# A change to a kernel

A Trainium2 kernel in raw Bass. Each change is traced through the code before it is run; then its result is given, and at the end why.

## The kernel

This version passes the check below. Parts that the changes do not touch are left out, as marked.

~~~python
import concourse.bass as bass
from concourse import mybir
from contextlib import ExitStack
F32 = mybir.dt.float32
F16 = mybir.dt.float16
BF16 = mybir.dt.bfloat16
I32 = mybir.dt.int32
U32 = mybir.dt.uint32
ALU = mybir.AluOpType
ACT = mybir.ActivationFunctionType
AX = mybir.AxisListType
P = 128
D = 128
BATCH, SEQ = 4, 1024
TOK = BATCH * SEQ
NT = TOK // P
CH = 512
NCH = TOK // CH
TPC = CH // P
DMA = 16
BLANK = 8
NOWHERE = 65536
ROW = D + 2
class Stage:
    def __init__(self, nc, name):
        self.nc, self.name, self.stack, self.sems = nc, name, ExitStack(), []
# ... lines 27 to 33 left out
    def sb(self, name, shape, dt=F32):
        return self.stack.enter_context(self.nc.sbuf_tensor(f"{self.name}_{name}", shape, dt))
    def ps(self, name, shape, dt=F32):
        return self.stack.enter_context(self.nc.psum_tensor(f"{self.name}_{name}", shape, dt))
    def sem(self, name):
        self.sems.append(self.nc.alloc_semaphore(f"{self.name}_{name}"))
        return self.sems[-1]
# ... lines 41 to 43 left out
    def __init__(self, eng, sem):
        self.eng, self.sem, self.n = eng, sem, 0
# ... lines 46 to 55 left out
        cleared, made = st.sem("cleared"), st.sem("made")
# ... lines 57 to 64 left out
def layernorm_stage(nc, ident, x_d, x, xn, xnT):
    NG = 4
# ... lines 67 to 71 left out
        loaded = [st.sem(f"loaded{g}") for g in range(NG)]
# ... lines 73 to 119 left out
def wide_attention_stage(nc, ident, xnT, w_q, w_k, w_v, o_d, sums_d, inv_d, max_d, w_d):
    HD = 64
    heads = P // HD
    groups = w_q.shape[1] // P
    KT = SEQ // P
    NC = SEQ // CH
# ... lines 126 to 135 left out
    PARTS = ((0, 0), (0, 1), (1, 0))
# ... lines 137 to 140 left out
    OUT_PARTS = {(1, 4): 0, (1, 5): 1, (1, 6): 2, (1, 7): 3}
# ... lines 142 to 144 left out
    BLK = 32
    BLOCKS = P // BLK
    assert w_q.shape[1] == SEQ and NC == 2 and heads == 2 and NI % 2 == 0 and UPC == NPROB
    with Stage(nc, "attn0") as st:
# ... lines 149 to 159 left out
        w_in = prob[:].rearrange("p n h q -> p (n h q)")[:, 0:3 * SEQ].rearrange("p (n e) -> p n e", n=3)
# ... lines 161 to 172 left out
        in_loaded, shift_in = ([st.sem(f"{n}{s}") for s in range(2)] for n in ("in_loaded", "shift_in"))
        shift_out = st.sem("shift_out")
# ... lines 175 to 183 left out
        def inputs():
            tokens = [(xnT[:, b * SEQ:(b + 1) * SEQ], [x[:, b * SEQ:(b + 1) * SEQ] for x in x_all], X_SCALE) for b in range(BATCH)]
            return tokens[:1] + [(w_in[:, n, :], [part[:, n, :] for part in w_all], W_SCALE) for n in range(3)] + tokens[1:]
# ... lines 187 to 254 left out
        def _(pool):
# ... lines 256 to 279 left out
            def normalise(i, slot, part):
# ... lines 281 to 283 left out
                width = NC * CH // len(OUT_PARTS)
# ... lines 285 to 291 left out
        def _(pe):
# ... lines 293 to 358 left out
            def body(i, slot, first, final):
                def beside(u):
# ... lines 361 to 463 left out
        def _(dve):
# ... lines 465 to 469 left out
            def merge(i, c):
                dve.wait_ge(maxed, U * i + (c + 1) * PER_HALF)
                tiles = slice(c * TPC, (c + 1) * TPC)
# ... lines 473 to 488 left out
            def body(i, slot, first, final):
                def beside(u):
# ... lines 491 to 514 left out
            for n, (src, parts, scale) in enumerate(inputs()):
                dve.wait_ge(all_hi, n + 1)
                V.scalar_tensor_tensor(out=parts[1], in0=src, scalar=scale, in1=parts[0], op0=ALU.mult, op1=ALU.subtract
# ... lines 518 to 520 left out
            dve.wait_ge(consts, 4)
            for m in range(U - LEAD):
                maximum(0, m)
                if m == PER_HALF - 1:
                    merge(0, 0)
                elif m == PER_HALF:
# ... lines 527 to 544 stand in the diff
    TILES = U * PAIR
    NPROB = 4 * HG
    RING = 3
# ... lines 548 to 550 left out
    BLK = 32
    BEHIND = 2
    LOOPS = (NI - 2) // 2
    SENDS = 2 * NT // NI
# ... lines 555 to 562 stand in the diff
        out = st.sb("out", [P, NQ, CH])
        job = beside(st)
# ... lines 565 to 577 stand in the diff
        def item_beside(i, slot, k):
            return (i + 1, 1 - slot, k - LEAD) if k >= LEAD else (i, slot, k - LEAD + U)
        def iterations(eng, body):
            body(0, 0, True, False)
            with eng.Fori(0, LOOPS) as j:
                body(2 * j + 1, 1, False, False)
                body(2 * j + 2, 0, False, False)
# ... lines 585 to 605 stand in the diff
                    sp.dma_start(max_d[slot, c].rearrange("a (j q) -> a j q", j=BLOCKS)[:, j, :],
                                 nmaxT[j * BLK:j * BLK + HG * TPC, c, :]).then_inc(shift_out, DMA)
                sp.wait_ge(shift_out, DMA * BLOCKS * (NQ * i + c + 1))
                for n in range(PAIR):
                    row = n * ROWS + STACK
                    sp.dma_start(qe[row:row + 1, slot, :, c * CH:(c + 1) * CH],
                                 max_d[slot, c].rearrange("(a m n t) q -> n a m (t q)", a=1, m=NP, n=PAIR)[n]).then_inc(shift_in[slot], DMA)
            def store(i, half):
                b, g = i // NG, i % NG
                sp.wait_ge(read_out, NQ * i + half + 1)
                for first, count, dst in ((0, R, o_d), (R, 1, l_d)):
                    for h in range(HG):
                        sp.dma_start(dst.rearrange("(g h r) t -> h g r t", h=HG, r=count)[
                                         h, bass.ds(g, 1), :, bass.ds(b * SEQ + half * CH, CH)].rearrange("a r t -> (a r) t"),
                                     out[h * COL + first:h * COL + first + count, half, :]).then_inc(stored[half], DMA)
            def body(i, slot, first, final, aside):
# ... lines 622 to 631 stand in the diff
                aside()
# ... lines 633 to 645 stand in the diff
                body(2 * j + 2, 0, False, False, lambda: job.clear(sp, j))
            body(NI - 1, 1, False, True, lambda: job.clear(sp, LOOPS))
            store(NI - 1, 1)
            for half in range(NQ):
# ... lines 650 to 656 stand in the diff
                nc.gpsimd.memset(out[:, half, 0:1], 0.0).then_inc(stored[half], 1)
            def hold(n):
                pool.wait_ge(scored, U * (n // SENDS) + LEAD + n % SENDS * (U - LEAD) // SENDS)
            job.run(pool, nc, hold)
        @block.tensor
        def _(pe):
            mm = nc.tensor.matmul
            def look(i, slot, m, first):
                c, pair, t, half = m // HALF_ITEMS, m // KT % NP, m // HALF_ITEMS * TPC + m % KT // 2, m % 2
                if m == 0:
                    pe.wait_ge(loaded[slot], DMA * LOADS * (i // 2 + 1))
# ... lines 668 to 674 left out
            def scores(i, slot, k, first):
                s, pair = divmod(k, NP)
                c, t = divmod(s, KT)
                if s % KT == 0 and pair == 0:
                    pe.wait_ge(shift_in[slot], DMA * SHIFTS * (NQ * (i // 2) + c + 1))
                if not (first and k < 1):
                    pe.wait_ge(exped, TILES * i + max(PAIR * k - RING + PAIR, 0))
# ... lines 682 to 686 left out
            def weigh(i, slot, w, first):
                s, p = divmod(w, NP)
                c, t = divmod(s, KT)
                if p == 0:
                    pe.wait_ge(exped, TILES * i + HG * (s + 1))
                if w == 0:
                    pe.wait_ge(v_loaded[slot], DMA * HG * (i // 2 + 1))
                if t == 0 and p == 0 and not (first and c == 0):
                    pe.wait_ge(read_out, NQ * i + c)
                cols = slice(p * COLS, (p + 1) * COLS)
# ... lines 697 to 716 left out
        def _(act):
            def read(i, half):
                act.wait_ge(weighed, U * i + (half + 1) * KT * NP)
                act.wait_ge(stored[half], 1 + DMA * STORES * i)
                nc.scalar.activation(out[:, half, :], acc[:], ACT.Copy).then_inc(read_out, 1)
            def body(i, slot, first, final):
                for k in range(U):
                    act.wait_ge(scored, U * i + k + 1)
                    if k % NP == 0 and not (first and PAIR * k < NPROB):
                        act.wait_ge(weighed, U * i + k + NP - NP * NPROB // HG)
# ... lines 727 to 736 left out
        def _(dve):
# ... lines 738 to 743 left out
            def merge(i, c, any_before):
                tiles = slice(c * TPC, (c + 1) * TPC)
# ... lines 746 to 749 left out
                if any_before:
                    dve.wait_ge(shift_out, DMA * BLOCKS * (NQ * (i - 1) + c + 1))
                V.transpose(nmaxT[:, c, :], nmax[:, c, :]).then_inc(max_ready, 1)
            def body(i, slot, first, final):
                for k in range(U):
# ... lines 755 to 757 left out
                    maximum(n, m)
                    if m == U - 1:
# ... lines 760 to 770 stand in the diff
                    merge(0, 0, False)
            iterations(dve, body)
def broadcast_rows(vec, n=P):
    return vec.partition_broadcast(n)
def output_projection(nc, name, o_d, sums_d, scale, w, bias, residual, s, beside=None):
    KH = o_d.shape[0] // P
    with Stage(nc, name) as st:
# ... lines 778 to 780 left out
        sums = st.sb("sums", [P, 2, KH, CH]) if sums_d is not None else None
# ... lines 782 to 784 left out
        consts, inverted, divided = (st.sem(n) for n in ("consts", "inverted", "divided"))
# ... lines 786 to 799 left out
        def _(sp):
            if job:
                job.load(sp)
            sp.dma_start(wt[:], w.rearrange("(k p) d -> p k d", p=P)).then_inc(consts, DMA)
            sp.dma_start(bias_b[:], broadcast_rows(bias)).then_inc(consts, DMA)
            def load(i, slot, first):
                if not first:
                    sp.wait_ge(projected, i - 1)
                sp.dma_start(o[:, slot, :, :], o_d.rearrange("(k p) t -> p k t", p=P)[:, :, bass.ds(i * CH, CH)]
                             ).then_inc(o_loaded[slot], DMA)
                if sums_d is not None:
                    sp.dma_start(sums[:, slot, :, :], sums_d.rearrange("(k p) t -> p k t", p=P)[:, :, bass.ds(i * CH, CH)]
                                 ).then_inc(o_loaded[slot], DMA)
# ... lines 813 to 854 left out
def project_and_route_stage(nc, ident, o_d, w, bias, s, xnT, router, router_bias, cT_d, beside, gated):
    KH = o_d.shape[0] // P
    E = 32
    PARTS = 3
    with Stage(nc, "out0") as st:
# ... lines 860 to 865 left out
        parts = st.sb("parts", [P, NT, PARTS, E], BF16)
# ... lines 867 to 870 left out
        before = st.sb("before", [P, 8, 8])
# ... lines 872 to 879 left out
        consts, projected, biased, summed = (st.sem(n) for n in ("consts", "projected", "biased", "summed"))
        o_loaded = [st.sem(f"o_loaded{n}") for n in range(2)]
        names = ("router_in", "made", "table_stored", "w_turned", "w_ready", "logits", "route_step", "scored", "parts_ready", "b_turned", "b_copied")
        (router_in, made, stored, w_turned, w_ready, logits, route_step, scored, parts_ready, b_turned, b_copied) = (st.sem(n) for n in names)
# ... lines 884 to 947 left out
        def _(dve):
# ... lines 949 to 999 left out
            def weights():
# ... lines 1001 to 1044 left out
def combine_stage(nc, name, ident, x, s, s_norm, f_d, f_turned, f_norm, x_out, xn_d, xnT):
    NG = 4
# ... lines 1047 to 1051 left out
    with Stage(nc, name) as st:
# ... lines 1053 to 1060 left out
        consts, dve_step, f_tp = st.sem("consts"), st.sem("dve_step"), st.sem("f_tp")
        loaded = [st.sem(f"loaded{g}") for g in range(NG)]
# ... lines 1063 to 1065 left out
        turned, evacuated, stored = (st.sem(n) for n in ("turned", "evacuated", "stored"))
# ... lines 1067 to 1231 left out
    LOADS = 6
    def __init__(self, ctx, nc, weights):
        self.HT = 17
        self.weights = weights
        self.raw = ctx.enter_context(nc.sbuf_tensor("gated_raw", [P, 3, self.HT, P], F32))
    def load(self, sp, loaded):
        w_gate, w_up, w_down, sh_gate, sh_up, sh_down = self.weights
        for n, (src, sh) in enumerate(((w_gate, sh_gate), (w_up, sh_up), (w_down, sh_down))):
            own = self.raw[:, n, 0:self.HT - 1, :]
            if n < 2:
                sp.dma_start(own, src.rearrange("(k e) i h -> (e i) k h", e=2)).then_inc(loaded, DMA)
            else:
                sp.dma_start(own.rearrange("h k (e i) -> h (k e) i", e=2), src.rearrange("e h i -> h e i")).then_inc(loaded, DMA)
            sp.dma_start(self.raw[:, n, self.HT - 1, :], sh).then_inc(loaded, DMA)
def gated_experts_stage(nc, ident, xnT, cT_d, gated, fT):
    E = 32
    HT = 17
# ... lines 1249 to 1251 left out
    PARTS = ((0, 0), (0, 1), (1, 0))
# ... lines 1253 to 1434 left out
class ExpertWeights:
    LOADS = 1
    def __init__(self, ctx, nc, name, weights_d):
        self.weights_d = weights_d
        E, _, F = weights_d[0].shape
        self.w2 = ctx.enter_context(nc.sbuf_tensor(f"{name}_w2", [P, E * F], F32))
    def load(self, sp, loaded):
        w2_d = self.weights_d[2]
        sp.dma_start(self.w2[:].rearrange("p (k d) -> p k d", d=D), w2_d.rearrange("e (k p) d -> p (e k) d", p=P)).then_inc(loaded, DMA)
# ... lines 1444 to 1448 left out
class RowScatter:
    def __init__(self, st, held, send_d, share_d, xs_d, weights, blank_d=None):
        self.held, self.send_d, self.share_d, self.xs_d, self.weights, self.blank_d = held, send_d, share_d, xs_d, weights, blank_d
        self.share = st.sb("share", [P, 2, NT])
        self.send = st.sb("send", [P, 2, NT], I32)
        self.rows = st.sb("sent_rows", [P, NT, ROW])
        self.loaded, self.sent, self.weights_in = st.sem("send_loaded"), st.sem("sent"), st.sem("weights_in")
        self.copied, self.numbered = st.sem("rows_copied"), st.sem("numbered")
        if blank_d is not None:
            self.blank, self.blank_made, self.blanked = st.sb("blank", [P, BLANK * D]), st.sem("blank_made"), st.sem("blanked")
            self.experts, self.clears = weights.weights_d[0].shape[0], blank_d.shape[0] // (P * BLANK)
    def load(self, sp):
        sp.dma_start(self.send[:], self.send_d[:]).then_inc(self.loaded, DMA)
        sp.dma_start(self.share[:], self.share_d[:]).then_inc(self.loaded, DMA)
# ... lines 1463 to 1493 left out
class DividedProjection:
    AT = 4
    ROUNDS = NT // AT
    def __init__(self, st, nc, o_d, sums_d, inv_d, scale, w, bias, s):
        self.nc, self.o_d, self.sums_d, self.inv_d, self.scale, self.w, self.bias, self.s = nc, o_d, sums_d, inv_d, scale, w, bias, s
        self.heads = sums_d.shape[0]
        assert TOK == P // self.heads * CH
        self.o, self.inv, self.sums = st.sb("attn_o", [P, TOK]), st.sb("attn_inv", [P, NCH, CH]), st.sb("attn_sums", [P, CH])
        self.wt, self.bias_b = st.sb("attn_wt", [P, D]), st.sb("attn_bias", [P, D])
        self.w_in, self.sums_in, self.inv_out, self.o_in, self.inverted, self.scaled, self.divided, self.projected, self.summed = (
            st.sem(n) for n in ("w_in", "sums_in", "inv_out", "o_in", "inverted", "scaled", "divided", "proj_done", "proj_summed"))
        self.inv_in = [st.sem(f"inv_in{n}") for n in range(NCH)]
    def pieces(self, a):
        return a.rearrange("h (n t) -> (h n) t", n=P // self.heads)
    def tiles(self, r):
        return range(r * self.AT, (r + 1) * self.AT)
    def load(self, sp):
        sp.dma_start(self.sums[:], self.pieces(self.sums_d)).then_inc(self.sums_in, DMA)
        sp.dma_start(self.wt[:], self.w).then_inc(self.w_in, DMA)
        sp.dma_start(self.bias_b[:], broadcast_rows(self.bias)).then_inc(self.w_in, DMA)
        sp.dma_start(self.o[:], self.o_d[:]).then_inc(self.o_in, DMA)
# ... lines 1515 to 1522 left out
        V = self.nc.vector
# ... lines 1524 to 1546 left out
def sorted_experts_stage(nc, name, ident, blocks, xs_d, expert_d, weights, y_d, beside=None):
# ... lines 1548 to 1550 left out
    UNROLL = 4
    NL = blocks // UNROLL
    assert blocks % UNROLL == 0 and NL >= 3
    with Stage(nc, name) as st:
# ... lines 1555 to 1568 left out
        (consts, x_turned, x_copied, projected, gelu_done, summed, b2_ready, y_ready, b1_turned, b1_ready) = (st.sem(n) for n in names)
        stored, kept = st.sem("stored"), st.sem("kept")
        loaded, w1_in = ([st.sem(f"{n}{u}") for u in range(UNROLL)] for n in ("loaded", "w1_in"))
# ... lines 1572 to 1625 left out
        def _(pool):
# ... lines 1627 to 1629 left out
            def send(n):
# ... lines 1631 to 1687 left out
        def _(act):
# ... lines 1689 to 1693 left out
            def body(n, u, first, final):
# ... lines 1695 to 1699 left out
                for k in range(FT):
                    own = slice(k * P, (k + 1) * P)
                    nc.scalar.activation(hidT[:, s, own], up[:, s, own], ACT.Gelu, bias=b1[:, bass.ds(e * FT + k, 1)]).then_inc(gelu_done, 1)
# ... lines 1703 to 1709 left out
        def _(dve):
            V = nc.vector
            def finish(n, s):
# ... lines 1713 to 1715 left out
                V.tensor_scalar(b2_share[:, s, :], b2[:, bass.ds(e * D, D)], share, None, ALU.mult).then_inc(b2_ready, 1)
# ... lines 1717 to 1737 left out
                iterations(dve, with_division, attention)
            else:
                iterations(dve, body)
# ... lines 1741 to 1753 stand in the diff
        part = [st.sb(f"part{n}", [P, 2, TOK], BF16) for n in range(3)]
        v = st.sb("v", [P, NT, D])
        zero = st.sb("zero", [P, blocks // NZ, ROW])
        wr, bias_b = st.sb("wr", [P, E]), st.sb("bias_b", [P, E])
        full = [P, NT, E]
        four = [P, NT, E, E]
        score, shifted, mask, hot, weight, rank, place, place2 = (
            st.sb(n, full) for n in ("score", "shifted", "mask", "hot", "weight", "rank", "place", "place2"))
        pair, pair2 = st.sb("pair", four), st.sb("pair2", four)
        before = st.sb("before", [P, E, E])
        earlier, ones = st.sb("earlier", [P, P]), st.sb("ones", [P, P])
        red = st.sb("red", [P, NT])
        count, room, start, end = (st.sb(n, [P, E]) for n in ("count", "room", "start", "end"))
        begun = st.sb("begun", [P, E, NT])
        spread = st.sb("spread", [P, E, E])
        slot, wsel = st.sb("slot", [P, 2, NT]), st.sb("wsel", [P, 2, NT])
        send_i = st.sb("send_i", [P, 2, NT], I32)
        first_i, first = st.sb("first_i", [P, blocks], I32), st.sb("first", [P, blocks])
        past, owner, owner_i = st.sb("past", [1, blocks, E]), st.sb("owner", [1, blocks]), st.sb("owner_i", [1, blocks], I32)
# ... lines 1773 to 1780 stand in the diff
            st.sem(n) for n in names)
        block = st.block()
        @block.sync
        def _(sp):
            sp.dma_start(wq[:], w_qkv).then_inc(w_in, DMA)
            for j in range(2):
                sp.dma_start(b_col[:, j:j + 1], column(b_qkv[j * D:(j + 1) * D])).then_inc(consts, DMA)
            sp.dma_start(bv_b[:], broadcast_rows(b_qkv[2 * D:3 * D])).then_inc(consts, DMA)
            sp.dma_start(wr[:], w).then_inc(router_in, DMA)
            sp.dma_start(bias_b[:], broadcast_rows(bias)).then_inc(router_in, DMA)
# ... lines 1791 to 1811 stand in the diff
            pool.wait_ge(zero_made, 1)
            nc.gpsimd.iota(zero[:, :, D:D + 1].bitcast(I32), [[0, blocks // NZ], [0, 1]], base=NOWHERE, channel_multiplier=0
                           ).then_inc(zero_made, 1)
            nc.gpsimd.memset(before[:], 1.0).then_inc(built, 1)
            nc.gpsimd.memset(earlier[:], 1.0).then_inc(built, 1)
            nc.gpsimd.memset(ones[:], 1.0).then_inc(built, 1)
            nc.gpsimd.iota(first_i[:], [[P, blocks]], base=0, channel_multiplier=0).then_inc(built, 1)
            pool.wait_ge(built, 4)
            nc.gpsimd.affine_select(out=before[:], in_=before[:], compare_op=ALU.is_ge, fill=0.0, base=-1,
# ... lines 1821 to 1826 stand in the diff
            pool.wait_ge(maps_stored, 3 * DMA)
        @block.tensor
        def _(pe):
            mm = nc.tensor.matmul
            def fill(n):
                c, j = divmod(n, 3)
                if n >= SLOTS:
                    c_old, j_old = divmod(n - SLOTS, 3)
                    if j_old < 2:
                        pe.wait_ge(high, 2 * c_old + j_old + 1)
                        pe.wait_ge(rested, 2 * c_old + j_old + 1)
                    else:
                        pe.wait_ge(v_ready, c_old + 1)
                if j < 2:
                    last = mm(ps[:, n % SLOTS, :], wq[:, j * D:(j + 1) * D], xnT[:, c * CH:(c + 1) * CH], start=True, stop=True)
                else:
                    for t in range(TPC):
                        last = mm(ps[:, n % SLOTS, t * P:(t + 1) * P], xnT[:, (c * TPC + t) * P:(c * TPC + t + 1) * P],
                                  wq[:, 2 * D:3 * D], start=True, stop=True)
                last.then_inc(filled, 1)
# ... lines 1847 to 1851 left out
            def count():
                pe.wait_ge(built, 6)
# ... lines 1854 to 1857 left out
            pe.wait_ge(w_in, DMA)
            for n in range(3):
                fill(n)
            pe.wait_ge(router_in, 2 * DMA)
            for h in range(4):
                score_tiles(h)
                fill(3 + h)
            for n in range(7, N):
                if n == 14:
                    count()
                fill(n)
        @block.scalar
        def _(act):
            def first_part(m):
                c, j = divmod(m, 2)
                act.wait_ge(filled, 3 * c + j + 1)
                nc.scalar.activation(part[0][:, j, c * CH:(c + 1) * CH], ps[:, (3 * c + j) % SLOTS, :], ACT.Identity, bias=b_col[:, j:j + 1]
                                     ).then_inc(high, 1)
            def second_part(m):
                c, j = divmod(m, 2)
                act.wait_ge(rested, m + 1)
                nc.scalar.activation(part[1][:, j, c * CH:(c + 1) * CH], rest[:, j, :], ACT.Copy).then_inc(middle, 1)
            act.wait_ge(consts, 3 * DMA)
            first_part(0)
            for m in range(2 * NCH):
                if m + 1 < 2 * NCH:
                    first_part(m + 1)
# ... lines 1885 to 1889 left out
        def _(dve):
# ... lines 1891 to 1897 left out
            def remainder(m):
                c, j = divmod(m, 2)
                dve.wait_ge(high, m + 1)
                if m >= 2:
                    dve.wait_ge(low, m - 1)
                V.scalar_tensor_tensor(out=rest[:, j, :], in0=ps[:, (3 * c + j) % SLOTS, :], scalar=b_col[:, j:j + 1],
                                       in1=part[0][:, j, c * CH:(c + 1) * CH], op0=ALU.add, op1=ALU.subtract).then_inc(rested, 1)
            def third_part(m):
                c, j = divmod(m, 2)
                cols = slice(c * CH, (c + 1) * CH)
                dve.wait_ge(middle, m + 1)
                V.tensor_tensor(part[2][:, j, cols], rest[:, j, :], part[1][:, j, cols], ALU.subtract).then_inc(low, 1)
            def values(c):
                dve.wait_ge(filled, 3 * c + 3)
                V.tensor_tensor(v[:, c * TPC:(c + 1) * TPC, :], ps[:, (3 * c + 2) % SLOTS, :].rearrange("p (t e) -> p t e", t=TPC),
                                bv_b[:].unsqueeze(1).to_broadcast([P, TPC, D]), ALU.add).then_inc(v_ready, 1)
            def scores():
                dve.wait_ge(router_in, 2 * DMA)
                dve.wait_ge(logits, 1)
                link(V.tensor_tensor(score[:], lg[:], per_expert(bias_b), ALU.add))
                link(V.reduce_max(red[:], score[:], AX.X))
                V.tensor_tensor(shifted[:], score[:], per_tok(red), ALU.subtract).then_inc(shifted_ready, 1)
            def softmax():
                dve.wait_ge(built, 6)
# ... lines 1922 to 1936 left out
            def weights():
# ... lines 1938 to 2012 left out
class SsmPowers:
    LOG = SEQ.bit_length() - 1
    KEPT = 5
    def __init__(self, st, A_r, A_i, B_r, B_i, C_r, C_i, kept_d):
        self.vecs, self.kept_d = (A_r, A_i, B_r, B_i, C_r, C_i), kept_d
        self.par, self.cols = st.sb("par", [P, 6]), st.sb("cols", [P, 13])
        self.turns, self.turn_tmp = st.sb("turns", [P, 3, self.LOG]), st.sb("turn_tmp", [P, 3])
        self.kept = st.sb("kept", [P, self.KEPT, SEQ])
        self.tmp, self.tmp2 = st.sb("tmp", [P, SEQ]), st.sb("tmp2", [P, SEQ])
        self.par_in, self.step, self.squared, self.rooted, self.finished, self.stored = (
            st.sem(n) for n in ("par_in", "step", "squared", "rooted", "finished", "stored"))
        self.based, self.turn_step, self.turned, self.doubled = (st.sem(n) for n in ("based", "turn_step", "turned", "doubled"))
    def load(self, sp):
        for n, vec in enumerate(self.vecs):
            sp.dma_start(self.par[:, n:n + 1], column(vec)).then_inc(self.par_in, DMA)
# ... lines 2028 to 2038 left out
        self.dve, self.V, self.link = dve, nc.vector, Chain(dve, self.step)
        V, link = self.V, self.link
# ... lines 2041 to 2083 left out
    def to_unit(self, done=None):
# ... lines 2085 to 2089 left out
        last = self.V.tensor_tensor(self.sn, self.sn, self.t, ALU.mult)
# ... lines 2091 to 2119 left out
        V, link, n = self.V, self.link, 1 << k
# ... lines 2121 to 2125 left out
        link(V.scalar_tensor_tensor(out=Er[:, n:2 * n], in0=Ei[:, 0:n], scalar=nsn, in1=tmp[:, 0:n], op0=ALU.mult, op1=ALU.add))
        last = V.scalar_tensor_tensor(out=Ei[:, n:2 * n], in0=Er[:, 0:n], scalar=sn, in1=tmp2[:, 0:n], op0=ALU.mult, op1=ALU.add)
# ... lines 2128 to 2133 left out
        V, link, tmp, tmp2 = self.V, self.link, self.tmp, self.tmp2
        Er, Ei, Wr, Wi = (self.kept[:, n, :] for n in range(4))
        link(V.tensor_scalar(tmp[:], Er, self.wr, None, ALU.mult))
        link(V.scalar_tensor_tensor(out=Wr, in0=Ei, scalar=self.nwi, in1=tmp[:], op0=ALU.mult, op1=ALU.add))
        link(V.tensor_scalar(tmp2[:], Ei, self.wr, None, ALU.mult))
        V.scalar_tensor_tensor(out=Wi, in0=Er, scalar=self.wi, in1=tmp2[:], op0=ALU.mult, op1=ALU.add).then_inc(self.finished, 1)
def combine_and_send_stage(nc, ident, x, s, f_d, f_norm, xnT, w, bias, blocks, xs_d, expert_d, weights, powers_d, skip):
    NG = 4
# ... lines 2142 to 2148 left out
    with Stage(nc, "mix1") as st:
# ... lines 2150 to 2160 left out
        before = st.sb("before", [P, E, E])
# ... lines 2162 to 2166 left out
        slot, kept_pick = st.sb("slot", [P, 2, GT]), st.sb("kept_pick", [P, 2, GT])
        send = st.sb("send", [P, 2, NT], I32)
        owner = st.sb("owner", [1, E, blocks // E], I32)
# ... lines 2170 to 2175 left out
        loaded = [st.sem(f"loaded{g}") for g in range(NG)]
# ... lines 2177 to 2182 left out
        (made, zero_made, zeroed, owner_made, owner_stored, logits, shifted_ready, exped, mask_ready, counted, maps_ready, sent, weights_in) = (
            st.sem(n) for n in names)
# ... lines 2185 to 2477 left out
    LOADS = 13
    def __init__(self, ctx, nc, index_b, index_t, sg_w, sg_b, eg_w, eg_b, exp_bias, ew1, eb1, ew2, eb2, ew3, eb3, ln_g, ln_b):
        sb = lambda n, shape, dt=F32: ctx.enter_context(nc.sbuf_tensor(f"chosen_{n}", shape, dt))
        self.M, E, H = index_b.shape[0] // P, 8, 64
        M, F, FT = self.M, E * H, E * H // P
        self.index_b, self.index_t = index_b, index_t
        self.ib, self.it, self.row = (sb(n, [P, M], I32) for n in ("ib", "it", "row"))
        self.fb, self.ft, self.neg = (sb(n, [P, M]) for n in ("fb", "ft", "neg"))
        self.x = sb("x", [P, M, D])
        self.raw = sb("raw", [P, 3, FT, P])
        self.gr, self.gbias, self.xbias = sb("gr", [E + 1, D]), sb("gbias", [1, E + 1]), sb("xbias", [P, E])
        self.b12, self.b3 = sb("b12", [1, 2, F]), sb("b3", [E, D])
        self.gamma, self.beta = sb("gamma", [P, H]), sb("beta", [P, H])
        one = lambda v: v.rearrange("(a n) -> a n", a=1)
        self.pairs = ((self.raw[:, 0, :, :], ew1.rearrange("(k e) h d -> (e h) k d", e=2)),
                      (self.raw[:, 1, :, :], ew2.rearrange("(k e) h d -> (e h) k d", e=2)),
                      (self.raw[:, 2, :, :].rearrange("d k (e h) -> d (k e) h", e=2), ew3.rearrange("e d h -> d e h")),
                      (self.gr[0:E, :], eg_w), (self.gr[E:E + 1, :], sg_w), (self.gbias[:, 0:E], one(eg_b)), (self.gbias[:, E:E + 1], one(sg_b)),
                      (self.xbias[:], broadcast_rows(exp_bias)), (self.b12[:, 0, :], one(eb1.rearrange("e h -> (e h)"))),
                      (self.b12[:, 1, :], one(eb2.rearrange("e h -> (e h)"))), (self.b3[:], eb3),
                      (self.gamma[:], broadcast_rows(ln_g)), (self.beta[:], broadcast_rows(ln_b)))
    def load(self, sp, index_in, inputs_in):
        for m in range(self.M):
            for dst, src in ((self.ib, self.index_b), (self.it, self.index_t)):
                sp.dma_start(dst[:, m:m + 1], column(src[m * P:(m + 1) * P])).then_inc(index_in, DMA)
        for dst, src in self.pairs:
            sp.dma_start(dst, src).then_inc(inputs_in, DMA)
# ... lines 2505 to 2509 left out
        link(V.scalar_tensor_tensor(out=self.fb[:], in0=self.fb[:], scalar=float(SEQ), in1=self.ft[:], op0=ALU.mult, op1=ALU.add))
        V.tensor_copy(self.row[:], self.fb[:]).then_inc(row_ready, 1)
    def at(self, m):
        return bass.IndirectOffsetOnAxis(ap=self.row[:, m:m + 1].bitcast(U32), axis=0)
def linear_and_shared_stage(nc, ident, xnT, Wq, bq, Wk, bk, Wv, bv, Wg, bg, Wo, bo, s, sw1, sb1, sw2, sb2, sw3, sb3, ln_g, ln_b, f_d, chosen, xn_d):
    DH = 256
    HALF = DH // P
# ... lines 2517 to 2520 left out
    with Stage(nc, "linattn") as st:
        wq, wk, wg, wo = st.sb("wq", [P, DH]), st.sb("wk", [P, DH]), st.sb("wg", [P, DH]), st.sb("wo", [P, HALF, D])
        wkv = st.sb("wkv", [P, 2 * DH])
        b_col = st.sb("b_col", [P, 2, HALF])
# ... lines 2525 to 2549 left out
        late = st.ps("late", [P, TPC, P])
# ... lines 2551 to 2565 left out
            def load(ready, *pairs):
                for dst, src in pairs:
                    sp.dma_start(dst, src).then_inc(ready, DMA)
# ... lines 2569 to 2711 left out
        def _(act):
            def take_qk(n, p, base):
                act.wait_ge(filled, base + p + 1)
                nc.scalar.activation(qkT[:, n % 2, p // 2, p % 2, :], piece[:, p % 2, :], ACT.Identity,
                                     bias=b_col[:, p // 2, p % 2:p % 2 + 1]).then_inc(emptied, 1)
# ... lines 2717 to 2725 left out
            def copy_group(g):
                act.wait_ge(z_turned, g + 1)
                nc.scalar.activation(zT[0:H, :], late[0:H, :, :].rearrange("h t p -> h (t p)"), ACT.Identity, scale=affine[:, 0:1],
                                     bias=affine[:, 1:2]).then_inc(z_copied, 1)
# ... lines 2730 to 2871 left out
        before = st.sb("before", [P, E, E])
# ... lines 2873 to 3015 left out
def recurrent_block_kernel(nc, a, out):
    def scratch(name, shape, dt=F32):
        return nc.dram_tensor(name, shape, dt).ap()
    def inputs(prefix, names):
        return [a[prefix + n] for n in names.split()]
# ... lines 3021 to 3023 left out
    BLOCKS = 2 * TOK // P + 8
    sorted_x, picked = scratch("sorted_x", [BLOCKS * P, ROW]), [scratch(f"picked{n}", [2 * TOK, D]) for n in range(2)]
    send = scratch("send", [P, 2, NT], I32)
    pick_weight, owner = scratch("pick_weight", [P, 2, NT]), scratch("owner", [1, BLOCKS], I32)
    with ExitStack() as ctx:
        ident = ctx.enter_context(nc.sbuf_tensor("identity", [P, P], F32))
        xnT = ctx.enter_context(nc.sbuf_tensor("xnT", [P, TOK], F32))
        x, s = (ctx.enter_context(nc.sbuf_tensor(n, [P, NT, D], F32)) for n in ("x", "s"))
        make_identity(nc, ident)
        def sorted_experts(layer, blocks, weights, beside=None):
            sorted_experts_stage(nc, f"experts{layer}", ident, blocks, sorted_x[0:blocks * P, :], owner[:, 0:blocks], weights,
                                 picked[layer - 1], beside)
        layernorm_stage(nc, ident, a["L0_attn_x"].rearrange("b t d -> (b t) d"), x, s, xnT)
        o0 = scratch("o0", [8, P, TOK])
        wide_attention_stage(nc, ident, xnT, *inputs("L0_attn_", "w_q w_k w_v"), o0, scratch("sums0", [2, 4, CH]),
                             scratch("inv0", [2, 4, CH]), scratch("max0", [2, 2, 8, P], BF16), scratch("w0", [2, P, 3, SEQ], F16))
        powers = scratch("powers", [P, SsmPowers.KEPT, SEQ])
        with ExitStack() as held:
            gated = GatedInputs(held, nc, inputs("L0_ffn_", "w_gate w_up w_down sh_gate sh_up sh_down"))
            project_and_route_stage(nc, ident, o0.rearrange("g r t -> (g r) t"), a["L0_attn_w_proj"], a["L0_attn_b_proj"], s, xnT,
                                    a["L0_ffn_gate_w"], a["L0_ffn_gate_bias"], cT,
                                    lambda st: SsmPowers(st, *inputs("L2_attn_", "A_real A_imag B_real B_imag C_real C_imag"), powers), gated)
            fT = held.enter_context(nc.sbuf_tensor("fT", [P, TOK], F32))
            gated_experts_stage(nc, ident, xnT, cT, gated, fT)
# ... lines 3048 to 3059 stand in the diff
        ROOM = 5 * TOK // 4 // P
        with ExitStack() as held:
            weights = ExpertWeights(held, nc, "experts2", inputs("L2_ffn_", "w1 b1 w2 b2"))
            combine_and_send_stage(nc, ident, x, s, picked[0], (a["L1_ffn_gamma"], a["L1_ffn_beta"], 1e-5), xnT,
                                   *inputs("L2_ffn_", "w_router b_router"), ROOM, sorted_x[0:ROOM * P, :], owner[:, 0:ROOM], weights, powers,
                                   a["L2_attn_D"])
            sorted_experts(2, ROOM, weights)
        combine_stage(nc, "mix2", ident, x, s, None, picked[1], False, None, None, xn, xnT)
        with ExitStack() as held:
            chosen = RoutedInputs(held, nc, *inputs(
# ... lines 3070 to 3088 left out
~~~

## The check

Each version is built for the chip and then run in the instruction-level simulator with its race detector on. The run must end, and the outputs must be finite and agree with the reference within bounds. A version can fail by a data race, a semaphore race, a deadlock, NaN or inf, wrong values, a read of memory that it has not written, or a refusal by the build. The simulator fills memory that was never written with NaN and refuses most reads of bytes that still belong to an earlier tile.

## Change 1, to the kernel above

~~~diff
--- before.py
+++ after.py
@@ -527,18 +527,48 @@
                     turn(0, 0, False)
             iterations(dve, body)
             invert(NI - 1)
-def narrow_attention_stage(nc, ident, q_d, k_d, v_d, o_d, l_d, max_d, beside):
-    HEADS, R = 16, 8
-    HG = 4
-    PAIR = 2
-    NP = HG // PAIR
-    COL = P // HG
-    NG = HEADS // HG
+class NarrowInputs:
+    HEADS, R, HG, PAIR = 16, 8, 4, 2
+    NP, COL, NG, ROWS = HG // PAIR, P // HG, HEADS // HG, P // PAIR
     Q_PARTS, K_PARTS = (0, 0, 1, 1, 0, 2), (0, 1, 0, 1, 2, 0)
-    STACK = len(Q_PARTS) * R
-    ROWS = P // PAIR
+    KT = SEQ // P
+    LOADS = 2 * len(Q_PARTS) * PAIR
+    FIRST_STORES = 2 * 3 + NG
+    STORES = (BATCH - 1) * FIRST_STORES
+    def __init__(self, ctx, nc, q_d, k_d, v_d):
+        self.nc, self.q_d, self.k_d, self.v_d = nc, q_d, k_d, v_d
+        sb = lambda name, shape, dt: ctx.enter_context(nc.sbuf_tensor(f"narrow_{name}", shape, dt))
+        self.qe, self.ke = (sb(n, [P, 2, self.NP, SEQ], BF16) for n in ("qe", "ke"))
+        self.v = sb("v", [P, 2, self.KT, self.HG, self.COL], F32)
+        sem = lambda name: nc.alloc_semaphore(f"narrow_{name}")
+        self.loaded, self.v_loaded = ([sem(f"{n}{s}") for s in range(2)] for n in ("loaded", "v_loaded"))
+        self.filled, self.first_stored, self.stored = sem("filled"), sem("first_stored"), sem("inputs_stored")
+        self.sems = [*self.loaded, *self.v_loaded, self.filled, self.first_stored, self.stored]
+    def fill(self, pool):
+        for n in range(self.PAIR):
+            row = n * self.ROWS + self.ROWS // 2
+            self.nc.gpsimd.memset(self.ke[row:row + self.ROWS // 2, :, :, :], 1.0).then_inc(self.filled, 1)
+            pool.wait_ge(self.filled, n + 1)
+        self.nc.gpsimd.memset(self.v[:], 1.0).then_inc(self.filled, 1)
+    def load(self, sp, i, slot):
+        b, g, count = i // self.NG, i % self.NG, self.HG * self.R
+        for dst, src, order in ((self.qe, self.q_d, self.Q_PARTS), (self.ke, self.k_d, self.K_PARTS)):
+            for blk, part in enumerate(order):
+                parts = src[part][bass.ds(g * count, count), bass.ds(b * SEQ, SEQ)].rearrange("(m n r) t -> n r m t", n=self.PAIR, r=self.R)
+                for n in range(self.PAIR):
+                    row = n * self.ROWS + blk * self.R
+                    sp.dma_start(dst[row:row + self.R, slot, :, :], parts[n]).then_inc(self.loaded[slot], DMA)
+    def load_v(self, sp, i, slot):
+        b, g = i // self.NG, i % self.NG
+        for h in range(self.HG):
+            sp.dma_start(self.v[:, slot, :, h, 0:self.R],
+                         self.v_d[bass.ds(g, 1), bass.ds(b * SEQ, SEQ), h * self.R:(h + 1) * self.R].rearrange("a (t p) e -> p (a t) e", p=P)
+                         ).then_inc(self.v_loaded[slot], DMA)
+def narrow_attention_stage(nc, inputs, o_d, l_d, max_d, beside):
+    R, HG, PAIR, NP, COL, NG, KT = (inputs.R, inputs.HG, inputs.PAIR, inputs.NP, inputs.COL, inputs.NG, inputs.KT)
+    STACK = len(inputs.Q_PARTS) * R
+    ROWS = inputs.ROWS
     NI = BATCH * NG
-    KT = SEQ // P
     NQ = SEQ // CH
     STEPS = NQ * KT
     U = STEPS * NP
@@ -555,8 +585,8 @@
     COLS = CH // NP
     assert LOOPS + 1 == 8 and NI % 2 == 0 and NP == 2 and NQ == 2 and TILES % NPROB == 0 and HG * TPC <= BLK
     with Stage(nc, "attn1") as st:
-        qe, ke = st.sb("qe", [P, 2, NP, SEQ], BF16), st.sb("ke", [P, 2, NP, SEQ], BF16)
-        v = st.sb("v", [P, 2, KT, HG, COL])
+        qe, ke, v, loaded, v_loaded, LOADS = inputs.qe, inputs.ke, inputs.v, inputs.loaded, inputs.v_loaded, inputs.LOADS
+        st.sems.extend(inputs.sems)
         prob = st.sb("prob", [P, NPROB, CH])
         half_max = st.sb("half_max", [P, 2, HG, KT])
         nmax, nmaxT = st.sb("nmax", [P, NQ, BLK], BF16), st.sb("nmaxT", [P, NQ, BLK], BF16)
@@ -565,13 +595,12 @@
         peek = st.ps("peek", [P, NPEEK, PAIR, CH])
         score = st.ps("score", [P, RING, CH])
         acc = st.ps("acc", [P, CH])
-        loaded, v_loaded, shift_in = ([st.sem(f"{n}{s}") for s in range(2)] for n in ("loaded", "v_loaded", "shift_in"))
-        shift_out, cleared, ones_made = st.sem("shift_out"), st.sem("cleared"), st.sem("ones_made")
+        shift_in = [st.sem(f"shift_in{s}") for s in range(2)]
+        shift_out, cleared = st.sem("shift_out"), st.sem("cleared")
         stored = [st.sem(f"stored{half}") for half in range(NQ)]
         peeked, maxed, merged, max_ready, scored, exped, weighed, read_out = (
             st.sem(n) for n in ("peeked", "maxed", "merged", "max_ready", "scored", "exped", "weighed", "read_out"))
         block = st.block()
-        LOADS = 2 * len(Q_PARTS) * PAIR
         SHIFTS = PAIR
         STORES = 2 * HG
         BLOCKS = P // BLK
@@ -585,21 +614,6 @@
             body(NI - 1, 1, False, True)
         @block.sync
         def _(sp):
-            def load(i, slot, first=False):
-                b, g = i // NG, i % NG
-                for dst, src, order in ((qe, q_d, Q_PARTS), (ke, k_d, K_PARTS)):
-                    if first and dst is ke:
-                        sp.wait_ge(ones_made, 2 * PAIR)
-                    for blk, part in enumerate(order):
-                        parts = src[part][bass.ds(g * HG * R, HG * R), bass.ds(b * SEQ, SEQ)].rearrange("(m n r) t -> n r m t", n=PAIR, r=R)
-                        for n in range(PAIR):
-                            sp.dma_start(dst[n * ROWS + blk * R:n * ROWS + (blk + 1) * R, slot, :, :], parts[n]).then_inc(loaded[slot], DMA)
-            def load_v(i, slot):
-                b, g = i // NG, i % NG
-                for h in range(HG):
-                    sp.dma_start(v[:, slot, :, h, 0:R],
-                                 v_d[bass.ds(g, 1), bass.ds(b * SEQ, SEQ), h * R:(h + 1) * R].rearrange("a (t p) e -> p (a t) e", p=P)
-                                 ).then_inc(v_loaded[slot], DMA)
             def shift(i, slot, c):
                 sp.wait_ge(max_ready, NQ * i + c + 1)
                 for j in range(BLOCKS):
@@ -622,10 +636,10 @@
                 if not final:
                     if not first:
                         sp.wait_ge(scored, U * i)
-                    load(i + 1, 1 - slot)
+                    inputs.load(sp, i + 1, 1 - slot)
                     if not first:
                         sp.wait_ge(weighed, U * i)
-                    load_v(i + 1, 1 - slot)
+                    inputs.load_v(sp, i + 1, 1 - slot)
                 shift(i, slot, 1)
                 if not first:
                     store(i - 1, 1)
@@ -633,13 +647,11 @@
                 store(i, 0)
                 if not final:
                     shift(i + 1, 1 - slot, 0)
-            load(0, 0, True)
-            sp.wait_ge(cleared, 1)
-            load_v(0, 0)
-            sp.wait_ge(cleared, 3)
+            sp.wait_ge(cleared, 2)
             job.load(sp)
             shift(0, 0, 0)
             sp.wait_ge(job.blank_made, 1)
+            sp.wait_ge(inputs.stored, DMA * inputs.STORES)
             body(0, 0, True, False, lambda: job.load_expert(sp, LOOPS))
             with sp.Fori(0, LOOPS) as j:
                 body(2 * j + 1, 1, False, False, lambda: job.load_expert(sp, j))
@@ -650,7 +662,6 @@
                 sp.wait_ge(stored[half], 1 + DMA * STORES * NI)
         @block.gpsimd
         def _(pool):
-            nc.gpsimd.memset(v[:], 1.0).then_inc(cleared, 1)
             for c in range(NQ):
                 nc.gpsimd.memset(nmax[:, c, :], 0.0).then_inc(cleared, 1)
             for half in range(NQ):
@@ -760,11 +771,7 @@
                         merge(n, 1, not first)
                     elif m == HALF_ITEMS - 1:
                         merge(n, 0, True)
-            for n in range(PAIR):
-                for slot in range(2):
-                    row = n * ROWS + ROWS // 2
-                    V.memset(ke[row:row + ROWS // 2, slot, :, :], 1.0).then_inc(ones_made, 1)
-            dve.wait_ge(cleared, 3)
+            dve.wait_ge(cleared, 2)
             for m in range(U - LEAD):
                 maximum(0, m)
                 if m == HALF_ITEMS - 1:
@@ -1741,13 +1748,14 @@
             finish(blocks - 1, 1)
 def column(vec):
     return vec.rearrange("(p a) -> p a", a=1)
-def dispatch_and_project_stage(nc, xnT, w, bias, blocks, xs_d, send_d, weight_d, expert_d, w_qkv, b_qkv, q_d, k_d, v_d):
+def dispatch_and_project_stage(nc, xnT, w, bias, blocks, xs_d, send_d, weight_d, expert_d, w_qkv, b_qkv, later):
     HEADS, HD, GROUP = 16, 8, 4
     CPB = SEQ // CH
     N = 3 * NCH
     SLOTS = 4
     E = 8
     NZ = 4
+    q_d, k_d, v_d = later.q_d, later.k_d, later.v_d
     with Stage(nc, "proj1") as st:
         wq, b_col, bv_b = st.sb("wq", [P, 3 * D]), st.sb("b_col", [P, 2]), st.sb("bv_b", [P, D])
         rest = st.sb("rest", [P, 2, CH])
@@ -1773,8 +1781,8 @@
         ps = st.ps("ps", [P, SLOTS, CH])
         lg = st.ps("lg", [P, NT, E])
         ranked, tallied = st.ps("ranked", [P, 2, NT, E]), st.ps("tallied", [P, 2, NT, E])
-        names = ("w_in", "consts", "filled", "high", "rested", "middle", "low", "v_ready", "stored")
-        w_in, consts, filled, high, rested, middle, low, v_ready, stored = (st.sem(n) for n in names)
+        names = ("w_in", "consts", "filled", "high", "rested", "middle", "low", "v_ready")
+        w_in, consts, filled, high, rested, middle, low, v_ready = (st.sem(n) for n in names)
         names = ("router_in", "built", "zero_made", "zeroed", "logits", "shifted_ready", "exped", "route_step", "mask_ready", "counted",
                  "maps_ready", "maps_stored")
         (router_in, built, zero_made, zeroed, logits, shifted_ready, exped, route_step, mask_ready, counted, maps_ready, maps_stored) = (
@@ -1791,21 +1799,23 @@
             sp.wait_ge(zero_made, 2)
             for n in range(NZ):
                 sp.dma_start(xs_d.rearrange("(n p r) d -> n p (r d)", n=NZ, p=P)[n], zero[:].rearrange("p r d -> p (r d)")).then_inc(zeroed, DMA)
-            n = 0
             for b in range(BATCH):
+                stored = later.stored if b else later.first_stored
                 cols = slice(b * SEQ, (b + 1) * SEQ)
                 for j, dst in enumerate((q_d, k_d)):
                     sp.wait_ge(low, 2 * CPB * (b + 1) - 1 + j)
                     for which in range(3):
                         sp.dma_start(dst[which][:, cols], part[which][:, j, cols]).then_inc(stored, DMA)
-                        n += 1
                 sp.wait_ge(v_ready, CPB * (b + 1))
                 for g in range(HEADS // GROUP):
                     sp.dma_start(v_d[g, cols, :].rearrange("(t p) e -> p t e", p=P),
                                  v[:, b * SEQ // P:(b + 1) * SEQ // P, g * GROUP * HD:(g + 1) * GROUP * HD]).then_inc(stored, DMA)
-                    n += 1
+                if b == 1:
+                    sp.wait_ge(later.first_stored, DMA * later.FIRST_STORES)
+                    sp.wait_ge(later.filled, later.PAIR + 1)
+                    later.load(sp, 0, 0)
+                    later.load_v(sp, 0, 0)
             sp.wait_ge(zeroed, NZ * DMA)
-            sp.wait_ge(stored, DMA * n)
         @block.gpsimd
         def _(pool):
             nc.gpsimd.memset(zero[:], 0.0).then_inc(zero_made, 1)
@@ -1821,6 +1831,8 @@
                                     pattern=[[1, E], [-1, E]], channel_multiplier=0).then_inc(built, 1)
             nc.gpsimd.affine_select(out=earlier[:], in_=earlier[:], compare_op=ALU.is_ge, fill=0.0, base=-1,
                                     pattern=[[1, P]], channel_multiplier=-1).then_inc(built, 1)
+            pool.wait_ge(built, 6)
+            later.fill(pool)
             for n, (dst, src) in enumerate(((send_d, send_i), (weight_d, wsel), (expert_d, owner_i))):
                 pool.wait_ge(maps_ready, n + 1)
                 pool.dma_start(dst[:], src[:]).then_inc(maps_stored, DMA)
@@ -3048,12 +3060,14 @@
             combine_stage(nc, "mix0", ident, x, s, (a["L0_attn_ln_gamma"], a["L0_attn_ln_beta"], 1e-6), fT, True, None, None, None, xnT)
         q1, k1 = scratch("q1", [3, P, TOK], BF16), scratch("k1", [3, P, TOK], BF16)
         v1, o1, sums1 = scratch("v1", [4, TOK, 32]), scratch("o1", [P, TOK]), scratch("sums1", [16, TOK])
-        dispatch_and_project_stage(nc, xnT, *inputs("L1_ffn_", "Wg bg"), BLOCKS, sorted_x, send, pick_weight, owner,
-                                   a["L1_attn_W_qkv"], a["L1_attn_b_qkv"], q1, k1, v1)
         with ExitStack() as held:
             weights = ExpertWeights(held, nc, "experts1", inputs("L1_ffn_", "W1 b1 W2 b2"))
-            narrow_attention_stage(nc, ident, q1, k1, v1, o1, sums1, scratch("max1", [2, 2, 16, P], BF16),
-                                   lambda st: RowScatter(st, s, send, pick_weight, sorted_x, weights, picked[1]))
+            with ExitStack() as narrow:
+                first = NarrowInputs(narrow, nc, q1, k1, v1)
+                dispatch_and_project_stage(nc, xnT, *inputs("L1_ffn_", "Wg bg"), BLOCKS, sorted_x, send, pick_weight, owner,
+                                           a["L1_attn_W_qkv"], a["L1_attn_b_qkv"], first)
+                narrow_attention_stage(nc, first, o1, sums1, scratch("max1", [2, 2, 16, P], BF16),
+                                       lambda st: RowScatter(st, s, send, pick_weight, sorted_x, weights, picked[1]))
             inv1 = scratch("inv1", [16, TOK])
             sorted_experts(1, BLOCKS, weights, lambda st: DividedProjection(st, nc, o1, sums1, inv1, D ** -0.5, a["L1_attn_W_out"],
                                                                             a["L1_attn_b_out"], s))
~~~

### Trace

1. The hunks in order.
 - `NarrowInputs` now owns `qe`, `ke`, `v`, `loaded`, `v_loaded`, `filled`, `first_stored` and `stored`, plus the fill and load methods.
 - `narrow_attention_stage` borrows these and extends `st.sems`.
 - Its allocation list loses `qe`, `ke`, `v`, and its semaphores lose `ones_made`.
 - The local `load` and `load_v` go, and `body` calls the methods.
 - The first loads leave attn1. `cleared` is waited at 2, and `inputs.stored` is waited before `body(0, ...)`.
 - The Pool memset of `v` and the Vector memsets of `ke` go.
 - proj1 takes `later`, splits its store semaphore, issues the first loads at b == 1, and drops the closing wait on `stored`.
 - Pool in proj1 runs `later.fill`.
 - The caller allocates `weights` and the narrow inputs around proj1.

2. Constants. NP = 2, COL = 32, NG = 4, ROWS = 64. LOADS = 2·6·2 = 24, which equals two tensors × six blocks × two halves in `load`. One batch stores 2·3 + 4 = 10 DMAs, so FIRST_STORES = 10. Batches 1 to 3 give 30 = STORES. The class body uses names defined above each line and has no comprehension over class names. The counts agree.

3. Are the ones placed before data lands on them? `fill` writes `ke` rows 32:64 and 96:128, both slots, then all of `v`. The loads write rows 0:48 and 64:112, so rows 32:48 and 96:112 overlap. `filled` goes 1, 2, 3, and SP waits for PAIR + 1 = 3 before `later.load(sp, 0, 0)`. `pool.wait_ge(self.filled, n + 1)` stands after each `ke` memset, so 3 covers all three. Slot 1 is first loaded in attn1, later on the same SP program. Row 48, which meets the shift row of `qe`, stays 1.0. Memset is legal for Pool on SBUF in both dtypes.

4. Can the fill deadlock proj1? Pool waits `built` at 6: four from three memsets and an iota, two from the selects. None depends on SP's later stores. SP at b == 1 waits for ten first stores already issued, and for Pool, which reaches the fill before `maps_ready`. Nothing circular appears.

5. Do the early loads read finished DRAM? i = 0 has b = 0, g = 0: `q_d`, `k_d` columns 0:1024 and `v_d[0, 0:1024]`. These are batch 0's stores, on `first_stored`, waited at 160. Stores of batches 2 and 3 touch other columns. In attn1, i = 1 loads after `sp.wait_ge(inputs.stored, DMA * inputs.STORES)`, 480. i = 4, the first of b = 1, comes later still. DRAM read-after-write is covered.

6. Consumer counts. `pe.wait_ge(loaded[slot], DMA * LOADS * (i // 2 + 1))` expects 384 for i = 0 on slot 0; the 24 loads issued in proj1 give it. `v_loaded[0]` gets 4·16 = 64, as `weigh` expects. These semaphores are not in proj1's `st.sems`, so a clear of that list would spare them. They join attn1's list, after whose use every count has been waited. The `cleared` count is now two `nmax` memsets, and both SP and Vector wait for 2.

7. Space. Identity, xnT, x and s take 512 + 3·16384 = 49664 bytes. The narrow inputs take 8192·3 = 24576. proj1 takes 71688 up to and including `v`, and the rest (`zero` 9360, eight `full` 8192, two pairs 16384, small ones) brings it to about 112728. That is 186968 plus `w2`. At F = 512 and E = 8 `w2` is 16384, total 203352 under about 212,800. F is not printed, so this remains a modest uncertainty.

8. What did the removed `sp.wait_ge(stored, DMA * n)` hold? It covered DRAM content and also the source buffers of the stores: `part[which][:, j, cols]` and proj1's `v`, which are `st.sb` allocations on that stage's stack. The new proj1 waits only for `first_stored` (batch 0) and `zeroed`. Stores of batches 1, 2 and 3, 30 DMAs, may still be reading `part` and `v` at stage end. Does `zeroed` imply them? It belongs to earlier DMAs. `maps_stored` belongs to Pool's DMAs. The Trainium skill's DMA page says that completion is not FIFO per issuing engine and that only the full semaphore count shows a transfer finished, so neither wait covers these reads.

9. Are those bytes reused before `inputs.stored` is met? Both stages open on the same stack level, above the narrow inputs. Offsets from that base in proj1, ignoring padding: `wq` 0:1536, `b_col`, `bv_b` to 2056, `rest` to 6152, `part0` 6152:22536, `part1` 22536:38920, `part2` 38920:55304, `v` 55304:71688. In attn1: `prob` with NPROB = 16 is 0:32768, `half_max` to 33024, `nmax` and `nmaxT` to 33280, `out` to 37376, then the job's `share`, `send`, `rows`, `blank`. So `prob` covers all of `part0`, including batch 3 at j = 0 (6152 + 6144 = 12296:14344), and much of `part1`.

10. Who orders the writes? Pool's first instruction in attn1, `nc.gpsimd.memset(nmax[:, c, :], 0.0)`, has no wait in front. `nmax` at 33024 is 2296 bytes into `part1`'s j = 1 half (base 30728), within batch 1 columns (2048:4096), whose store is counted on `later.stored` and unwaited. The `out` memsets at 33280 and 35328 fall in the same half, batches 1 and 2. SP runs `job.load(sp)` and `shift(0, 0, 0)` before the `inputs.stored` wait. ScalarE's exponentials into `prob` need `scored`, which needs `shift_in`, released by that earlier shift. Only SP ever waits for `inputs.stored`, so Pool and ScalarE have no edge from the store reads.

11. Could the stage boundary close it? The `Stage` exit, lines 27 to 33, is left out. An engine barrier would order instructions issued on the engines, not the completion of SP's unwaited stores. The DMA page states that the completion semaphore is the ordering a kernel author has. In the printed lines nothing waits on it there.

12. Weighing. The fill, load counts, DRAM ordering and deadlock checks close. Space has an unknown F but looks sufficient. The unordered reuse is structural: DMA reads of `part` from proj1 against attn1 writes to the same SBUF bytes, starting with the `nmax` memset. It exists on every schedule as a missing edge, even if the transfers happen to finish in time. The forecast is that the race detector reports a write-after-read on SBUF at the start of attn1.

Verdict before the run: it fails with a data race (chance of passing: 15 in 100).

### Result

The version failed with a data race.

~~~text
RaceCondition: Single-core race (core 0)
WRITE(attn1_nmax) without proper synchronization with prior op READ(proj1_part1) that updates narrow_inputs_stored to 80, but this WRITE only waited on narrow_inputs_stored >= 0 since its last clear or decrement (269 increments before that are not counted). The prior op is SDMA packets on HWDGE queue of SP (qSPDynamicHW) engines 0,1,2,3,4,5,6,7,8,9,10,11,12,13,14,15 (#866 on engine 0).
Prior Instruction I-7235 :  SP DMACopy out=[dt.bfloat16@k1_set+525312:[[4096, 128], [1, 1024]]] in=[dt.bfloat16@proj1_part1_set+5120:[[8192, 128], [1, 1024]]] queue=qSPDynamicHW mode=Copy oob_is_err=True cce_op=AluOpType.bypass single_packet=False ant_dge_precooked=True  update:S[narrow_inputs_stored]+=16
Current Instruction I-8330 :  PL Memset out=[dt.bfloat16@attn1_nmax_set:[[64, 128], [1, 32]]] mode=Const constant=0  update:S[attn1_cleared]++1
~~~

## Trying a fix

Steps 8 to 10 found it. The `k1` store of `proj1_part1` at offset 5120 is batch 1, j = 1; it raises `narrow_inputs_stored` to 80, while Pool's `attn1_nmax` memset waited for 0. SP needs the full 480 before proj1 closes, which covers every reuse at once.

~~~diff
--- before.py
+++ after.py
@@ -1817,4 +1817,5 @@
                     later.load_v(sp, 0, 0)
             sp.wait_ge(zeroed, NZ * DMA)
+            sp.wait_ge(later.stored, DMA * later.STORES)
         @block.gpsimd
         def _(pool):
~~~

The 30 stores of batches 1 to 3 bring `later.stored` to 480, so the new wait can end; the ten of batch 0 are waited at b == 1. The early loads write only the narrow inputs, which outlive proj1. The later wait in attn1 is now redundant. What remains is the left-out stage exit, likely the same barrier that the old wait relied on, and a second fault around the early loads that this race hid. Chance of passing: 87 in 100.

The patched version passed the check.

The pass confirms that SP's wait for 480 at proj1's end orders the store reads before attn1's writes; the patched version was not run on a chip. The patch cures the fault and keeps the early loads. It gives up the overlap of the last stores with attn1's start, and makes attn1's own `sp.wait_ge(inputs.stored, DMA * inputs.STORES)` redundant. That the stage exit passes SP's wait on to Pool rested on left-out lines, as the forecast said.

## Why change 1 failed

The deciding rule is in the DMA page of the Trainium skill: the full completion count shows that a DMA is done with its bytes. A later packet's write in the same ring also comes after the read, but the memset waited for neither. Before the change, proj1's closing `sp.wait_ge(stored, DMA * n)`, with n = 40 and hence 640, gave that for every store source. A chip could be harmed too, since a late read would put attn1's bytes into `k1`. Whether timing would hide it was not run.

The trace in hindsight. Step 8 decided it by asking what the removed wait protected besides DRAM, and step 9 with the Pool half of step 10 led to the memset reported. Step 10 is too wide where it says that ScalarE has no edge from the store reads: its exponentials into `prob` have one. Step 7 guessed F = 512; the run reached simulation, so the space doubt is settled. Steps 6 and 11 touched the left-out `Stage` lines; the message confirms that nothing there orders these reads before the memset by itself, and the pass shows that SP's wait in proj1 is enough. SP issues the copies of `shift(0, 0, 0)` to `max_d` after all the stores, on the same queue. Each copies 16 rows on both sides and so runs on all 16 engines, where its writes come after the stores' reads in each ring. SP waits for `shift_out` before it fills `shift_in`, and `scored` follows from that, so the `prob` overlap of step 9 is no race of its own. Pool's memsets have no such chain before them.

To carry over. When a stage's closing wait on its stores is moved into the next stage, check the SBUF source buffers as well as the DRAM results: every engine that first writes the reused bytes must be ordered after those reads, or the sources must outlive the move.
